# GroupNorm + attention: full static unroll of the row schedule, x transposed straight from the resident image, one DMA transpose for both probability halves, new load and statistics timing

A Trainium2 kernel in raw Bass, reviewed for correctness before it was run.

## The reference

~~~python
import numpy as np
import jax
import jax.numpy as jnp
def _softmax(x, axis=-1):
    return jax.nn.softmax(x, axis=axis)
def _gelu(x):
    return jax.nn.gelu(x, approximate=True)
def _silu(x):
    return jax.nn.silu(x)
def _sigmoid(x):
    return jax.nn.sigmoid(x)
def _layernorm(x, axis=-1, eps=1e-5):
    m = jnp.mean(x, axis=axis, keepdims=True)
    v = jnp.var(x, axis=axis, keepdims=True)
    return (x - m) / jnp.sqrt(v + eps)
def _scatter_add(tgt, idx, src, axis=0):
    return tgt.at[idx].add(src)
def _segment_sum(src, seg, n):
    return jax.ops.segment_sum(src, seg, n)
kernel_name = 'mk_conv_preact_d1_conv_nhwc128_6d1b78'
def setup_inputs(seed: int = 0):
    np.random.seed(seed)
    _w = jnp.asarray
    def _rec_inputs():
        import jax
        import jax.numpy as jnp
        _gk = jax.random.key(seed)
        x = -0.000125 + 0.9999 * jax.random.normal(jax.random.fold_in(_gk, 1), (16, 64, 256, 128), jnp.float32)
        return x
    x = _rec_inputs()
    def _L0_conv_setup():
        import jax, jax.numpy as jnp
        import numpy as np
        NUM_HEAD = 2
        key = jax.random.key(seed)
        k1, k2, k3 = jax.random.split(key, 3)
        B, G, L, C = (16, 64, 256, 128)
        x = jax.random.normal(k1, (B, G, L, C), dtype=jnp.float32)
        W_qkv = jax.random.normal(k2, (3 * C, C), dtype=jnp.float32) * C ** (-0.5)
        b_qkv = jax.random.normal(k3, (3 * C,), dtype=jnp.float32) * 0.02
        return {'x': x, 'W_qkv': W_qkv, 'b_qkv': b_qkv}
    _L0_conv_all = _L0_conv_setup()
    _L0_conv_in = {k: v for k, v in _L0_conv_all.items() if k in ('W_qkv', 'b_qkv', )}
    del _L0_conv_all
    return {
        "x": x,
        "L0_conv_W_qkv": _L0_conv_in["W_qkv"],
        "L0_conv_b_qkv": _L0_conv_in["b_qkv"],
    }
def reference(x, L0_conv_W_qkv, L0_conv_b_qkv):
    import jax
    import jax.numpy as jnp
    def _L0_conv_ref(x, W_qkv, b_qkv):
        import jax, jax.numpy as jnp
        import numpy as np
        NUM_HEAD = 2
        B, G, L, C = x.shape
        H = NUM_HEAD
        c = C // H
        scale = C ** 0.5
        qkv = jnp.einsum('bglc,dc->bgld', x, W_qkv) + b_qkv
        qkv = qkv.reshape(B, G, L, 3, H, c).transpose(3, 0, 1, 4, 2, 5)
        q, k, v = (qkv[0], qkv[1], qkv[2])
        score = jnp.einsum('bghlc,bghmc->bghlm', q, k) / scale
        score = jax.nn.softmax(score, axis=-1)
        out = jnp.einsum('bghlm,bghmc->bghlc', score, v)
        out = out.transpose(0, 1, 3, 2, 4).reshape(B, G, L, C)
        return out
    def _gn(v, G=32, eps=1e-5):
        B_, H_, W_, C_ = v.shape
        g = v.reshape(B_, H_, W_, G, C_ // G)
        m = jnp.mean(g, axis=(1, 2, 4), keepdims=True)
        s = jnp.var(g, axis=(1, 2, 4), keepdims=True)
        return ((g - m) / jnp.sqrt(s + eps)).reshape(v.shape)
    def _ln_c(v, eps=1e-6):
        m = jnp.mean(v, axis=-1, keepdims=True)
        s = jnp.var(v, axis=-1, keepdims=True)
        return (v - m) / jnp.sqrt(s + eps)
    def _ln_t(v, eps=1e-5):
        m = jnp.mean(v, axis=-1, keepdims=True)
        s = jnp.var(v, axis=-1, keepdims=True)
        return (v - m) / jnp.sqrt(s + eps)
    def _to_tokens(v):
        B_, H_, W_, C_ = v.shape
        return v.reshape(B_, H_ * W_, C_)
    def _from_tokens(t, like):
        return t.reshape(like.shape)
    x = x + _L0_conv_ref(_gn(x), L0_conv_W_qkv, L0_conv_b_qkv)
    return x
_drawn_inputs = setup_inputs
def setup_inputs(seed=0):
    import zlib
    import numpy as np
    out = dict(_drawn_inputs(seed))
    spreads = {}
    factors = {}
    for name, (base, spread) in spreads.items():
        noise = np.random.default_rng([zlib.crc32(name.encode()), seed]).standard_normal(out[name].shape)
        drawn = base * np.exp(spread * noise) if base else spread * noise
        out[name] = jnp.asarray(drawn.astype(out[name].dtype))
    for name, factor in factors.items():
        out[name] = (out[name] * factor).astype(out[name].dtype)
    return out
~~~

## The kernel before

This version passed the check below.

~~~python
import math
from contextlib import ExitStack
import concourse.bass as bass
from concourse import mybir
F32 = mybir.dt.float32
F32R = mybir.dt.float32r
F16 = mybir.dt.float16
I32 = mybir.dt.int32
ALU = mybir.AluOpType
ACT = mybir.ActivationFunctionType
AX = mybir.AxisListType
P = 128
UNROLL = 4
P_SCALE = 2.0 ** 15
V_TOP = 2.0 ** 14
EPS = 1e-5
def groupnorm_attention(nc: bass.Bass, x: bass.AP, w: bass.AP, b: bass.AP, out: bass.AP):
    IMAGES, ROWS, TOK, C = x.shape
    HEADS, GROUPS = 2, 32
    HC = C // HEADS
    GC = C // GROUPS
    J = TOK // P
    BLOCKS = IMAGES * ROWS
    LAST = BLOCKS - 1
    SCALE = 1.0 / math.sqrt(C)
    NORM_COUNT = ROWS * TOK * GC
    HALF_COUNT = ROWS * J * GC // 2
    assert C == P and J == 2 and ROWS * J * GC == 512 and BLOCKS % UNROLL == 0
    FINISH = 12
    STATS_FROM = ROWS - FINISH - GROUPS
    assert STATS_FROM % UNROLL == 0 and FINISH % UNROLL == 0
    X_AHEAD = 2
    MEASURE = "measure"
    LOADS = 4
    LB = ROWS // LOADS
    SETTLE = UNROLL
    LAG = STATS_FROM
    LOAD_ROWS = 2
    CHUNKS = ROWS // LOAD_ROWS
    QK, PAIR = HEADS * J * TOK, HEADS * J * J
    x_img = x.rearrange("n r (p j) c -> n p r (j c)", j=J)
    out_rows = out.rearrange("n r (p j) c -> (n r) p (j c)", j=J)
    with ExitStack() as ctx:
        def sb(name, shape, dt=F32):
            return ctx.enter_context(nc.sbuf_tensor(name, shape, dt))
        def bank(name):
            return ctx.enter_context(nc.psum_tensor(name, [P, 512], F32))
        def sem(name):
            return ctx.enter_context(nc.semaphore(name))
        image = sb("image", [P, 2, ROWS, J * C])
        x_ring = sb("x_ring", [P, 4, J * C])
        y_ring = sb("y_ring", [P, 4, J * C])
        xc = sb("xc", [P, 4, TOK])
        qk = sb("qk", [P, 2, 2, TOK])
        prob = sb("prob", [P, 2, QK])
        p_hi = sb("p_hi", [P, 2, QK], F16)
        p_lo = sb("p_lo", [P, 2, QK], F16)
        pt_hi = sb("pt_hi", [P, 4, PAIR, P], F16)
        pt_lo = sb("pt_lo", [P, 4, PAIR, P], F16)
        v_hi = sb("v_hi", [P, 4, J, HEADS, HC + 1], F16)
        v_lo = sb("v_lo", [P, 4, J, HEADS, HC + 1], F16)
        neg_max = sb("neg_max", [P, 2, HEADS, J])
        rsum = sb("rsum", [P, 2, J * HEADS])
        o_norm = sb("o_norm", [P, 2, J * HEADS, HC])
        ident = sb("ident", [P, P])
        w_in = sb("w_in", [P, 3, C])
        b_in = sb("b_in", [P, 3])
        w_t = sb("w_t", [P, 3, C])
        w_norm = sb("w_norm", [P, 2, 3, C])
        bound = sb("bound", [P, 3])
        v_scale = sb("v_scale", [P, 4])
        spread = sb("spread", [P, 2, P])
        vb_row = sb("vb_row", [P, C])
        vb_hi = sb("vb_hi", [P, C], F16)
        vb_split = sb("vb_split", [P, C], F16)
        half_ones = sb("half_ones", [P, P], F16)
        bn = sb("bn", [P, GROUPS, 2, 3])
        first_bn = sb("first_bn", [P, GROUPS, 2 * LOADS, 3])
        first_dev = sb("first_dev", [P, GROUPS, 2 * LOADS])
        st = sb("st", [P, 6, GROUPS])
        dev = sb("dev", [P, GROUPS, 2])
        wide = sb("wide", [P, 2, GROUPS, GC])
        norm = sb("norm", [P, 2, 2])
        mean_of = sb("mean_of", [P, P])
        var_of = sb("var_of", [P, P])
        xt_bank = bank("xt_bank")
        qk_bank = bank("qk_bank")
        v_bank = bank("v_bank")
        s_pair = [ctx.enter_context(nc.psum_tensor(f"s_pair{m}", [P, HEADS * 512], F32)) for m in range(2)]
        s_bank = [[s_pair[m][:, h * 512:(h + 1) * 512] for h in range(HEADS)] for m in range(2)]
        o_bank = bank("o_bank")
        o_view = o_bank[:, 0:J * HEADS * (HC + 1)].rearrange("p (a c) -> p a c", c=HC + 1)
        first_in = [sem(f"first_in{i}") for i in range(LOADS)]
        loaded = [sem(f"loaded{i}") for i in range(2)]
        ring_in = sem("ring_in")
        stored = [sem(f"stored{i}") for i in range(2)]
        hi_in = [sem(f"hi_in{i}") for i in range(2)]
        lo_in = [sem(f"lo_in{i}") for i in range(2)]
        xt_done = sem("xt_done")
        xc_done = sem("xc_done")
        qk_done = sem("qk_done")
        qkc_done = sem("qkc_done")
        v_done = sem("v_done")
        vhi_done = sem("vhi_done")
        vlo_done = sem("vlo_done")
        s_done = sem("s_done")
        max_done = sem("max_done")
        exp_done = sem("exp_done")
        phi_done = sem("phi_done")
        plo_done = sem("plo_done")
        pv_done = sem("pv_done")
        rsum_done = sem("rsum_done")
        o_done = sem("o_done")
        y_done = sem("y_done")
        bn_done = sem("bn_done")
        stat_step = sem("stat_step")
        stat_mm = sem("stat_mm")
        w_loaded = sem("w_loaded")
        const_done = sem("const_done")
        setup_dve = sem("setup_dve")
        setup_pe = sem("setup_pe")
        waited = sem("waited")
        STAT_STEPS = 23
        MEANS_READY, SQUARES_READY, RSTD_READY = 1, 7, 21
        STAT_AT = J * HEADS * (HC + 1)
        STAT_MM_AT = (0, 2, 6)
        STAT_OPS_AT = {0: ((1,),), 1: ((2,), (3,), (4,), (5,)), 2: ((6,), (7,)), 3: ((8, 9), (10,), (11,), (12,)),
                       4: ((13,), (14,), (15,), (16,)), 5: ((17,), (18,), (19,), (20,)), 6: ((21,),),
                       7: ((22,), (23,))}
        block = ctx.enter_context(nc.Block())
        def known_below(base, n):
            return isinstance(base, int) and base < n
        def landed(base, v):
            return base * 8 + 16 * (v // 2 + 1)
        def wait_apart(eng, what, count):
            eng.wait_ge(what, count).then_inc(waited, 1)
        def schedule(eng, order, share=None, bring=None):
            def step(base, first_row, u, par, row=None, what=None, coming=None):
                def run(lead, stage, *head):
                    v = u + lead
                    if isinstance(base, int) and not 0 <= base + v <= LAST:
                        return
                    if row is None:
                        at = (par, first_row + v)
                    else:
                        at = (par if 0 <= row + lead < ROWS else 1 - par, (row + lead) % ROWS)
                    stage(*head, base, v, at)
                def next_image(place):
                    if what is not None and (place == MEASURE) == (what[0] == MEASURE):
                        share(base, u, par, what, place)
                if coming is not None and u % LOAD_ROWS == 0 and bring is not None:
                    bring(base, u, *coming)
                order(run, next_image)
            def run_image(img, par, first, last):
                final = isinstance(img, int) and img + 2 >= IMAGES
                g = img * ROWS
                start = SETTLE
                if first:
                    start = 2 * UNROLL
                    for i in range(-2 * UNROLL, start):
                        if bring is not None and i >= 0:
                            for c in range(i, CHUNKS - LAG // LOAD_ROWS, start):
                                bring(None, 0, 1, 1, c * LOAD_ROWS)
                        step(i // UNROLL * UNROLL, i // UNROLL * UNROLL, i % UNROLL, par, None, None,
                             (1, 1, ROWS - LAG + i) if i >= 0 else None)
                else:
                    for i in range(SETTLE):
                        step(g + i // UNROLL * UNROLL, 0, i % UNROLL, par, i, None,
                             None if last else (img + 1, 1 - par, ROWS - LAG + i))
                with eng.Fori(0, (STATS_FROM - start) // UNROLL) as t:
                    for u in range(UNROLL):
                        step(t * UNROLL + g + start, t * UNROLL + start, u, par, None, None,
                             None if last else (img + 1, 1 - par, t * UNROLL + (ROWS - LAG + start + u), first))
                with eng.Fori(0, GROUPS // UNROLL) as t:
                    for u in range(UNROLL):
                        step(t * UNROLL + g + STATS_FROM, t * UNROLL + STATS_FROM, u, par, None,
                             None if last else (MEASURE, img + 1, t * UNROLL + u),
                             None if final else (img + 2, par, t * UNROLL + (STATS_FROM - LAG + u)))
                for i in range(FINISH):
                    row = ROWS - FINISH + i
                    step(g + row // UNROLL * UNROLL, 0, row % UNROLL, par, row,
                         None if last else ("finish", img + 1, i), None if final else (img + 2, par, row - LAG))
                if last:
                    for i in range(2 * UNROLL):
                        step(g + ROWS + i // UNROLL * UNROLL, 0, i % UNROLL, par, ROWS + i)
            run_image(0, 0, True, False)
            for img in range(1, IMAGES):
                run_image(img, img % 2, False, img == IMAGES - 1)
        @block.sync
        def _(sp):
            def transpose_high(base, v, at):
                if not known_below(base, 4 - v):
                    wait_apart(sp, pv_done, base + (v - 3))
                wait_apart(sp, phi_done, base + (v + 1))
                sp.dma_start_transpose(pt_hi[:, v % 4, :, :], p_hi[:, v % 2, :]).then_inc(hi_in[v % 2], 16)
            def transpose_low(base, v, at):
                wait_apart(sp, plo_done, base + (v + 1))
                sp.dma_start_transpose(pt_lo[:, v % 4, :, :], p_lo[:, v % 2, :]).then_inc(lo_in[v % 2], 16)
            def store(base, v, at):
                if v % 2:
                    return
                k = v % 4 // 2
                sp.wait_ge(y_done, base + (v + 2))
                sp.dma_start(out_rows[bass.ds(base + v, 2)].rearrange("r p c -> p r c"),
                             y_ring[:, 2 * k:2 * k + 2, :]).then_inc(stored[k], 16)
            sp.dma_start(w_in[:, :, :], w.rearrange("(t d) c -> d t c", d=P)).then_inc(w_loaded, 16)
            for t in range(3):
                sp.dma_start(b_in[:, t:t + 1], b[t * P:(t + 1) * P].rearrange("(d a) -> d a", a=1)).then_inc(w_loaded, 16)
            for part in range(LOADS):
                sp.dma_start(image[:, 0, part * LB:(part + 1) * LB, :],
                             x_img[0, :, part * LB:(part + 1) * LB, :]).then_inc(first_in[part], 16)
            def order(run, next_image):
                run(-2, transpose_low)
                run(-7, store)
                run(-1, transpose_high)
            schedule(sp, order)
            for k in range(2):
                sp.wait_ge(stored[k], 16 * BLOCKS // 4)
        @block.tensor
        def _(pe):
            def x_transpose(base, v, at):
                m = v % 4
                pe.wait_ge(ring_in, base + (v + 1))
                if not known_below(base, 1 - v):
                    pe.wait_ge(xc_done, base + v)
                for j in range(J):
                    mm = pe.transpose(xt_bank[:, j * P:(j + 1) * P], x_ring[:, m, j * C:(j + 1) * C], ident[:, :])
                mm.then_inc(xt_done, 1)
            def project_qk(base, v, at):
                pe.wait_ge(xc_done, base + (v + 1))
                if not known_below(base, 1 - v):
                    pe.wait_ge(qkc_done, base + v)
                for t in range(2):
                    mm = pe.matmul(qk_bank[:, t * TOK:(t + 1) * TOK], w_norm[:, at[0], t, :], xc[:, v % 4, :],
                                   start=True, stop=True)
                mm.then_inc(qk_done, 1)
            def project_v(base, v, at):
                if not known_below(base, 1 - v):
                    pe.wait_ge(vlo_done, base + v)
                pe.matmul(v_bank[:, 0:J * C], half_ones[:, :], vb_split[:, :].unsqueeze(1).broadcast_to([P, J, C]),
                          start=True, stop=False)
                for j in range(J):
                    mm = pe.matmul(v_bank[:, j * C:(j + 1) * C], xc[:, v % 4, j * P:(j + 1) * P],
                                   w_norm[:, at[0], 2, :], start=False, stop=(j == J - 1))
                mm.then_inc(v_done, 1)
            def scores(base, v, at):
                pe.wait_ge(qkc_done, base + (v + 1))
                if not known_below(base, 2 - v):
                    pe.wait_ge(exp_done, base + (v - 1))
                m = v % 2
                for a in range(J):
                    for h in range(HEADS):
                        c = slice(h * HC, (h + 1) * HC)
                        mm = pe.matmul(s_bank[m][h][:, a * TOK:(a + 1) * TOK], qk[c, m, 0, a * P:(a + 1) * P],
                                       qk[c, m, 1, :], start=True, stop=True)
                mm.then_inc(s_done, 1)
            def values(base, v, at):
                pe.wait_ge(hi_in[v % 2], landed(base, v))
                pe.wait_ge(lo_in[v % 2], landed(base, v))
                pe.wait_ge(vlo_done, base + (v + 1))
                if not known_below(base, 1 - v):
                    pe.wait_ge(o_done, base + v)
                m = v % 4
                for h in range(HEADS):
                    for a in range(J):
                        for j in range(J):
                            i = (h * J + a) * J + j
                            for n, (pp, vv) in enumerate(((pt_lo, v_hi), (pt_hi, v_lo), (pt_hi, v_hi))):
                                mm = pe.matmul(o_view[:, a * HEADS + h, :], pp[:, m, i, :], vv[:, m, j, h, :],
                                               start=(j == 0 and n == 0), stop=(j == J - 1 and n == 2))
                mm.then_inc(pv_done, 1)
            def statistics(n, part):
                if part == 0:
                    pe.wait_ge(stat_step, n + MEANS_READY)
                    pe.matmul(o_bank[:, STAT_AT:STAT_AT + GROUPS], mean_of[:, :], st[:, 0, :],
                              start=True, stop=True).then_inc(stat_mm, 1)
                elif part == 1:
                    pe.wait_ge(stat_step, n + SQUARES_READY)
                    pe.matmul(o_bank[:, STAT_AT:STAT_AT + GROUPS], var_of[:, :], st[:, 3, :], start=True, stop=True)
                    pe.transpose(o_bank[:, STAT_AT + GROUPS:STAT_AT + GROUPS + P],
                                 wide[:, 0, :, :].rearrange("p g c -> p (g c)"), ident[:, :]).then_inc(stat_mm, 1)
                else:
                    pe.wait_ge(stat_step, n + RSTD_READY)
                    pe.transpose(o_bank[:, STAT_AT:STAT_AT + P],
                                 wide[:, 1, :, :].rearrange("p g c -> p (g c)"), ident[:, :]).then_inc(stat_mm, 1)
            pe.wait_ge(const_done, 13)
            pe.wait_ge(setup_dve, 5)
            for t in range(3):
                pe.transpose(s_bank[0][0][:, t * P:(t + 1) * P], w_in[:, t, :], ident[:, :])
            for i in range(2):
                mm = pe.transpose(s_bank[0][1][:, i * P:(i + 1) * P], spread[:, i, :], ident[:, :])
            mm.then_inc(setup_pe, 1)
            for part in range(3):
                statistics(0, part)
            pe.wait_ge(stat_step, STAT_STEPS)
            def share(base, u, par, what, place):
                if what[0] == "finish" and what[2] in STAT_MM_AT:
                    pe.wait_ge(o_done, base + (u - 3))
                    statistics(what[1] * STAT_STEPS, STAT_MM_AT.index(what[2]))
            def order(run, next_image):
                run(0, scores)
                run(+1, project_qk)
                run(0, project_v)
                next_image(0)
                run(-3, values)
                run(+3, x_transpose)
            schedule(pe, order, share)
        @block.scalar
        def _(act):
            def x_copy(base, v, at):
                act.wait_ge(xt_done, base + (v + 1))
                if not known_below(base, 4 - v):
                    act.wait_ge(v_done, base + (v - 3))
                act.activation(xc[:, v % 4, :], xt_bank[:, 0:TOK], ACT.Identity,
                               bias=norm[:, at[0], 0:1]).then_inc(xc_done, 1)
            def qk_copy(base, v, at):
                act.wait_ge(qk_done, base + (v + 1))
                if not known_below(base, 2 - v):
                    act.wait_ge(s_done, base + (v - 1))
                for t in range(2):
                    ins = act.activation(qk[:, v % 2, t, :], qk_bank[:, t * TOK:(t + 1) * TOK], ACT.Identity,
                                         bias=b_in[:, t:t + 1])
                ins.then_inc(qkc_done, 1)
            def v_high(base, v, at):
                act.wait_ge(v_done, base + (v + 1))
                if not known_below(base, 4 - v):
                    act.wait_ge(pv_done, base + (v - 3))
                act.activation(v_hi[:, v % 4, :, :, 0:HC],
                               v_bank[:, 0:J * C].rearrange("p (j h c) -> p j h c", j=J, h=HEADS),
                               ACT.Copy).then_inc(vhi_done, 1)
            def exponent(h, base, v, at):
                m = v % 2
                if h == 0:
                    act.wait_ge(max_done, base + (v + 1))
                if h == 0 and not known_below(base, 2 - v):
                    act.wait_ge(plo_done, base + (v - 1))
                for a in range(J):
                    c = (h * J + a) * TOK
                    ins = act.activation(prob[:, m, c:c + TOK], s_bank[m][h][:, a * TOK:(a + 1) * TOK], ACT.Exp,
                                         bias=neg_max[:, m, h, a:a + 1])
                if h == HEADS - 1:
                    ins.then_inc(exp_done, 1)
            act.wait_ge(setup_dve, 16)
            def share(base, u, par, what, place):
                if what[0] == "finish" and what[2] == FINISH - X_AHEAD:
                    act.wait_ge(stat_step, (what[1] + 1) * STAT_STEPS)
            def order(run, next_image):
                next_image(0)
                run(-1, exponent, 0)
                run(-1, exponent, 1)
                run(+2, x_copy)
                run(+1, qk_copy)
                run(0, v_high)
            def bring(base, u, img, par, row, free=False):
                if not (free or base is None or known_below(base, LAG)):
                    act.wait_ge(y_done, base + (u + LOAD_ROWS - LAG))
                rows = bass.ds(row, LOAD_ROWS)
                act.dma_start(image[:, par, rows, :], x_img[img, :, rows, :]).then_inc(loaded[par], 16)
            schedule(act, order, share, bring)
        @block.vector
        def _(dve):
            def row_max(base, v, at):
                m = v % 2
                dve.wait_ge(s_done, base + (v + 1))
                if not known_below(base, 2 - v):
                    dve.wait_ge(exp_done, base + (v - 1))
                dve.tensor_reduce(neg_max[:, m, :, :].rearrange("p h a -> p (h a)"),
                                  s_pair[m][:, :].rearrange("p (b k) -> p b k", b=HEADS * J),
                                  AX.X, ALU.max, negate=True).then_inc(max_done, 1)
            def p_low(base, v, at):
                dve.wait_ge(phi_done, base + (v + 1))
                if not known_below(base, 2 - v):
                    dve.wait_ge(lo_in[v % 2], landed(base, v - 2))
                dve.scalar_tensor_tensor(out=p_lo[:, v % 2, :], in0=prob[:, v % 2, :], scalar=P_SCALE,
                                         in1=p_hi[:, v % 2, :], op0=ALU.mult,
                                         op1=ALU.subtract).then_inc(plo_done, 1)
            def v_low(base, v, at):
                dve.wait_ge(vhi_done, base + (v + 1))
                dve.tensor_tensor(v_lo[:, v % 4, :, :, 0:HC],
                                  v_bank[:, 0:J * C].rearrange("p (j h c) -> p j h c", j=J, h=HEADS),
                                  v_hi[:, v % 4, :, :, 0:HC], ALU.subtract).then_inc(vlo_done, 1)
            def sums(base, v, at):
                dve.wait_ge(pv_done, base + (v + 1))
                dve.reciprocal(rsum[:, v % 2, :], o_view[:, :, HC]).then_inc(rsum_done, 1)
            def divide(base, v, at):
                m = v % 2
                dve.wait_ge(rsum_done, base + (v + 1))
                if not known_below(base, 2 - v):
                    dve.wait_ge(y_done, base + (v - 1))
                dve.scalar_tensor_tensor(out=o_norm[:, m, :, :], in0=o_view[:, :, 0:HC], scalar=v_scale[:, 2:3],
                                         in1=rsum[:, m, :].unsqueeze(2).broadcast_to([P, J * HEADS, HC]),
                                         op0=ALU.mult, op1=ALU.mult).then_inc(o_done, 1)
            def measure(group, par):
                dve.bn_stats(bn[:, bass.ds(group, 1), :, :].rearrange("p g a b -> p (g a b)"),
                             image[:, par, :, :].rearrange("p r (j c) -> p (r j) c", j=J)[:, :, bass.ds(group * GC, GC)]
                             ).then_inc(bn_done, 1)
            def measure_first(part, group):
                ins = dve.bn_stats(first_bn[:, group, 2 * part:2 * part + 2, :].rearrange("p a b -> p (a b)"),
                                   image[:, 0, part * LB:(part + 1) * LB, :].rearrange(
                                       "p r (j c) -> p (r j) c", j=J)[:, :, group * GC:(group + 1) * GC])
                if part == LOADS - 1:
                    ins.then_inc(bn_done, 1)
            def statistics(n, images, par, k, parts, bn, dev):
                if k > 1:
                    dve.wait_ge(stat_step, n + (k - 1))
                if k == 1:
                    dve.wait_ge(bn_done, (images + 1) * GROUPS)
                    ins = dve.tensor_reduce(st[:, 0, :], bn[:, :, :, 1], AX.X, ALU.add)
                elif k == 2:
                    dve.wait_ge(stat_mm, images * 3 + 1)
                    ins = dve.tensor_scalar(st[:, 1, :], o_bank[:, STAT_AT:STAT_AT + GROUPS], 2.0 / parts, None, ALU.mult)
                elif k == 3:
                    ins = dve.tensor_tensor(dev[:, :, :], bn[:, :, :, 1],
                                            st[:, 1, :].unsqueeze(2).broadcast_to([P, GROUPS, parts]), ALU.subtract)
                elif k == 4:
                    ins = dve.tensor_tensor(dev[:, :, :], dev[:, :, :], dev[:, :, :], ALU.mult)
                elif k == 5:
                    ins = dve.scalar_tensor_tensor(out=dev[:, :, :], in0=dev[:, :, :], scalar=HALF_COUNT * 2.0 / parts,
                                                   in1=bn[:, :, :, 2], op0=ALU.mult, op1=ALU.add)
                elif k == 6:
                    ins = dve.tensor_reduce(st[:, 3, :], dev[:, :, :], AX.X, ALU.add)
                elif k == 7:
                    ins = dve.tensor_scalar(wide[:, 0, :, :], st[:, 1, :].unsqueeze(2).broadcast_to([P, GROUPS, GC]),
                                            -1.0, None, ALU.mult)
                elif k == 8:
                    dve.wait_ge(stat_mm, images * 3 + 2)
                    ins = dve.tensor_scalar(st[:, 4, :], o_bank[:, STAT_AT:STAT_AT + GROUPS], EPS, None, ALU.add)
                elif k == 9:
                    ins = dve.tensor_copy(norm[:, par, 0:1], o_bank[:, STAT_AT + GROUPS:STAT_AT + GROUPS + 1])
                elif k == 10:
                    ins = dve.tensor_scalar(st[:, 2, :].bitcast(I32), st[:, 4, :].bitcast(I32), 1, None,
                                            ALU.logical_shift_right)
                elif k == 11:
                    ins = dve.tensor_scalar(st[:, 5, :].bitcast(I32), st[:, 2, :].bitcast(I32), -1.0,
                                            float(0x5F3759DF), ALU.mult, ALU.add)
                elif k in (12, 15, 18):
                    ins = dve.tensor_tensor(st[:, 2, :], st[:, 5, :], st[:, 5, :], ALU.mult)
                elif k in (13, 16, 19):
                    ins = dve.scalar_tensor_tensor(out=st[:, 2, :], in0=st[:, 2, :], scalar=-0.5,
                                                   in1=st[:, 4, :], op0=ALU.mult, op1=ALU.mult)
                elif k in (14, 17, 20):
                    ins = dve.scalar_tensor_tensor(out=st[:, 5, :], in0=st[:, 2, :], scalar=1.5,
                                                   in1=st[:, 5, :], op0=ALU.add, op1=ALU.mult)
                elif k == 21:
                    ins = dve.tensor_copy(wide[:, 1, :, :], st[:, 5, :].unsqueeze(2).broadcast_to([P, GROUPS, GC]))
                elif k == 22:
                    dve.wait_ge(stat_mm, images * 3 + 3)
                    ins = dve.tensor_copy(norm[:, par, 1:2], o_bank[:, STAT_AT:STAT_AT + 1])
                else:
                    assert k == STAT_STEPS
                    ins = dve.tensor_scalar(w_norm[:, par, :, :], w_t[:, :, :], norm[:, par, 1:2], None, ALU.mult)
                ins.then_inc(stat_step, 1)
            n = [0]
            def chain(ins):
                n[0] += 1
                ins.then_inc(setup_dve, 1)
                dve.wait_ge(setup_dve, n[0])
            dve.wait_ge(w_loaded, 64)
            chain(dve.tensor_scalar(w_in[:, 0, :], w_in[:, 0, :], SCALE, None, ALU.mult))
            dve.tensor_reduce(bound[:, 0:1], w_in[:, 2, :], AX.X, ALU.add, apply_absolute_value=True)
            chain(dve.tensor_reduce(bound[:, 1:2], b_in[:, 2:3], AX.X, ALU.add, apply_absolute_value=True))
            chain(dve.tensor_scalar(bound[:, 2:3], bound[:, 0:1], math.sqrt(NORM_COUNT), bound[:, 1:2],
                                    ALU.mult, ALU.add))
            dve.wait_ge(const_done, 4)
            chain(dve.tensor_scalar(spread[:, 0, :], mean_of[:, :], 0.0, bound[:, 2:3], ALU.mult, ALU.add))
            chain(dve.tensor_scalar(spread[:, 1, :], mean_of[:, :], 0.0, b_in[:, 2:3], ALU.mult, ALU.add))
            dve.wait_ge(setup_pe, 1)
            chain(dve.tensor_reduce(v_scale[:, 0:1], s_bank[0][1][:, 0:P], AX.X, ALU.max))
            chain(dve.tensor_scalar(v_scale[:, 0:1], v_scale[:, 0:1], 2.0 ** -60, None, ALU.max))
            chain(dve.tensor_scalar(v_scale[:, 1:2].bitcast(I32), v_scale[:, 0:1].bitcast(I32), 0x7F800000, None,
                                    ALU.bitwise_and))
            chain(dve.tensor_scalar(v_scale[:, 2:3], v_scale[:, 1:2], 1.0 / V_TOP, None, ALU.mult))
            chain(dve.reciprocal(v_scale[:, 3:4], v_scale[:, 2:3]))
            chain(dve.tensor_copy(w_t[:, 0:2, :], s_bank[0][0][:, 0:2 * P].rearrange("p (t c) -> p t c", t=2)))
            chain(dve.tensor_scalar(w_t[:, 2, :], s_bank[0][0][:, 2 * P:3 * P], v_scale[:, 3:4], None, ALU.mult))
            chain(dve.tensor_scalar(vb_row[:, :], s_bank[0][1][:, P:2 * P], v_scale[:, 3:4], None, ALU.mult))
            chain(dve.tensor_copy(vb_hi[:, :], vb_row[:, :]))
            chain(dve.tensor_tensor(vb_split[:, :], vb_row[:, :], vb_hi[:, :], ALU.subtract))
            chain(dve.tensor_scalar(b_in[:, 0:1], b_in[:, 0:1], SCALE, None, ALU.mult))
            chain(dve.tensor_copy(vb_split[0:P // 2, :], vb_hi[0:P // 2, :]))
            assert n[0] == 17
            for part in range(LOADS):
                dve.wait_ge(first_in[part], 16)
                for group in range(GROUPS):
                    measure_first(part, group)
            for k in range(1, STAT_STEPS + 1):
                statistics(0, 0, 0, k, 2 * LOADS, first_bn, first_dev)
            dve.wait_ge(stat_step, STAT_STEPS)
            def share(base, u, par, what, place):
                if what[0] == MEASURE:
                    if u == 0:
                        dve.wait_ge(loaded[1 - par], (what[1] - 1 + par) * (8 * CHUNKS)
                                    + (1 - par) * (16 * CHUNKS))
                    measure(what[2], 1 - par)
                elif what[0] == "finish":
                    ops = STAT_OPS_AT.get(what[2], ())
                    if place < len(ops):
                        for k in ops[place]:
                            statistics(what[1] * STAT_STEPS, what[1], 1 - par, k, 2, bn, dev)
                    elif place == 0 and what[2] == FINISH - X_AHEAD:
                        dve.wait_ge(stat_step, (what[1] + 1) * STAT_STEPS)
            def order(run, next_image):
                run(-2, p_low)
                run(-4, sums)
                next_image(0)
                run(-1, v_low)
                next_image(1)
                run(-4, divide)
                next_image(2)
                run(0, row_max)
                next_image(3)
                next_image(MEASURE)
            schedule(dve, order, share)
        @block.gpsimd
        def _(pool):
            def p_high(base, v, at):
                if not known_below(base, 2 - v):
                    wait_apart(pool, hi_in[v % 2], landed(base, v - 2))
                    wait_apart(pool, plo_done, base + (v - 1))
                wait_apart(pool, exp_done, base + (v + 1))
                pool.tensor_scalar(p_hi[:, v % 2, :], prob[:, v % 2, :], P_SCALE, 1.0, ALU.mult,
                                   ALU.mult).then_inc(phi_done, 1)
            def refill(base, v, at):
                par, row = at
                if not known_below(base, 4 - v):
                    wait_apart(pool, xt_done, base + (v - 3))
                pool.tensor_copy(x_ring[:, v % 4, :],
                                 image[:, par, bass.ds(row, 1), :].rearrange("p a c -> p (a c)")).then_inc(ring_in, 1)
            def finish(base, v, at):
                par, row = at
                m = v % 4
                pool.wait_ge(o_done, base + (v + 1))
                if not known_below(base, 4 - v):
                    pool.wait_ge(stored[m // 2], base * 4 + 16 * (v // 4))
                pool.tensor_tensor(y_ring[:, m, :], image[:, par, bass.ds(row, 1), :].rearrange("p a c -> p (a c)"),
                                   o_norm[:, v % 2, :, :].rearrange("p a c -> p (a c)"), ALU.add).then_inc(y_done, 1)
            pool.memset(ident[:, :], 0.0).then_inc(const_done, 1)
            pool.memset(mean_of[:, :], 1.0 / (2 * P)).then_inc(const_done, 1)
            pool.memset(var_of[:, :], 1.0 / NORM_COUNT).then_inc(const_done, 1)
            pool.wait_ge(const_done, 3)
            pool.affine_select(out=ident[:, :], in_=ident[:, :], compare_op=ALU.not_equal, fill=1.0, base=0,
                               pattern=[[-1, P]], channel_multiplier=1).then_inc(const_done, 1)
            for m in range(4):
                pool.memset(v_hi[:, m, :, :, HC:HC + 1], 1.0).then_inc(const_done, 1)
                pool.memset(v_lo[:, m, :, :, HC:HC + 1], 0.0).then_inc(const_done, 1)
            pool.memset(half_ones[:, :], 2.0 / P).then_inc(const_done, 1)
            pool.wait_ge(first_in[0], 16)
            def order(run, next_image):
                run(0, p_high)
                run(+6, refill)
                run(-4, finish)
            schedule(pool, order)
_INS = ["x", "L0_conv_W_qkv", "L0_conv_b_qkv"]
def kernel(**inputs):
    import numpy as _np
    import concourse.bacc as _bacc
    from concourse import mybir as _mybir
    from concourse.bass_utils import run_bass_kernel_spmd as _run
    nc = _bacc.Bacc("TRN2", target_bir_lowering=False, num_devices=1)
    arrays, args = {}, []
    for name in _INS:
        a = _np.ascontiguousarray(inputs[name])
        arrays[f"in_{name}_dram"] = a
        args.append(nc.dram_tensor(f"in_{name}_dram", a.shape, _mybir.dt.from_np(a.dtype), kind="ExternalInput").ap())
    shape = inputs["x"].shape
    args.append(nc.dram_tensor("out_0_dram", shape, _mybir.dt.float32, kind="ExternalOutput").ap())
    groupnorm_attention(nc, *args)
    r = _run(nc, [arrays], core_ids=[0])
    return r.results[0]["out_0_dram"]
~~~

## The change

The change replaces the dynamic row loops with one static walk over all 1024 blocks. Every engine derives its image, row, statistics work and prefetch from the block number. It removes the GpSimd refill copy and its ring, so TensorE transposes x directly from the resident image. The high and low fp16 probability halves share one buffer, which a single DMA transpose moves. Loads start 8 rows behind, the next image is measured over 40 rows, and its statistics finish over 16 rows.

~~~diff
--- before.py
+++ after.py
@@ -25,10 +25,10 @@
     SCALE = 1.0 / math.sqrt(C)
     NORM_COUNT = ROWS * TOK * GC
     HALF_COUNT = ROWS * J * GC // 2
     assert C == P and J == 2 and ROWS * J * GC == 512 and BLOCKS % UNROLL == 0
-    FINISH = 12
-    STATS_FROM = ROWS - FINISH - GROUPS
+    FINISH = 16
+    STATS_FROM = 8
     assert STATS_FROM % UNROLL == 0 and FINISH % UNROLL == 0
     X_AHEAD = 2
     MEASURE = "measure"
     LOADS = 4
@@ -47,17 +47,16 @@
             return ctx.enter_context(nc.psum_tensor(name, [P, 512], F32))
         def sem(name):
             return ctx.enter_context(nc.semaphore(name))
         image = sb("image", [P, 2, ROWS, J * C])
-        x_ring = sb("x_ring", [P, 4, J * C])
         y_ring = sb("y_ring", [P, 4, J * C])
         xc = sb("xc", [P, 4, TOK])
         qk = sb("qk", [P, 2, 2, TOK])
         prob = sb("prob", [P, 2, QK])
-        p_hi = sb("p_hi", [P, 2, QK], F16)
-        p_lo = sb("p_lo", [P, 2, QK], F16)
-        pt_hi = sb("pt_hi", [P, 4, PAIR, P], F16)
-        pt_lo = sb("pt_lo", [P, 4, PAIR, P], F16)
+        p_both = sb("p_both", [P, 2, 2, QK], F16)
+        p_hi, p_lo = p_both[:, :, 0, :], p_both[:, :, 1, :]
+        pt_both = sb("pt_both", [P, 4, 2 * PAIR, P], F16)
+        pt_hi, pt_lo = pt_both[:, :, 0:PAIR, :], pt_both[:, :, PAIR:2 * PAIR, :]
         v_hi = sb("v_hi", [P, 4, J, HEADS, HC + 1], F16)
         v_lo = sb("v_lo", [P, 4, J, HEADS, HC + 1], F16)
         neg_max = sb("neg_max", [P, 2, HEADS, J])
         rsum = sb("rsum", [P, 2, J * HEADS])
@@ -91,12 +90,10 @@
         o_bank = bank("o_bank")
         o_view = o_bank[:, 0:J * HEADS * (HC + 1)].rearrange("p (a c) -> p a c", c=HC + 1)
         first_in = [sem(f"first_in{i}") for i in range(LOADS)]
         loaded = [sem(f"loaded{i}") for i in range(2)]
-        ring_in = sem("ring_in")
         stored = [sem(f"stored{i}") for i in range(2)]
-        hi_in = [sem(f"hi_in{i}") for i in range(2)]
-        lo_in = [sem(f"lo_in{i}") for i in range(2)]
+        both_in = [sem(f"both_in{i}") for i in range(2)]
         xt_done = sem("xt_done")
         xc_done = sem("xc_done")
         qk_done = sem("qk_done")
         qkc_done = sem("qkc_done")
@@ -120,83 +117,62 @@
         setup_dve = sem("setup_dve")
         setup_pe = sem("setup_pe")
         waited = sem("waited")
         STAT_STEPS = 23
+        MEASURE_ROWS = ROWS - FINISH - STATS_FROM
         MEANS_READY, SQUARES_READY, RSTD_READY = 1, 7, 21
         STAT_AT = J * HEADS * (HC + 1)
-        STAT_MM_AT = (0, 2, 6)
-        STAT_OPS_AT = {0: ((1,),), 1: ((2,), (3,), (4,), (5,)), 2: ((6,), (7,)), 3: ((8, 9), (10,), (11,), (12,)),
-                       4: ((13,), (14,), (15,), (16,)), 5: ((17,), (18,), (19,), (20,)), 6: ((21,),),
-                       7: ((22,), (23,))}
+        STAT_MM_AT = (0, 4, 11)
+        STAT_OPS_AT = {0: ((1,),), 1: ((2,), (3,)), 2: ((4,), (5,)), 3: ((6,), (7,)), 5: ((8, 9), (10,)),
+                       6: ((11,), (12,)), 7: ((13,), (14,)), 8: ((15,), (16,)), 9: ((17,), (18,)),
+                       10: ((19,), (20,), (21,)), 12: ((22,), (23,))}
         block = ctx.enter_context(nc.Block())
         def known_below(base, n):
             return isinstance(base, int) and base < n
         def landed(base, v):
             return base * 8 + 16 * (v // 2 + 1)
         def wait_apart(eng, what, count):
             eng.wait_ge(what, count).then_inc(waited, 1)
         def schedule(eng, order, share=None, bring=None):
-            def step(base, first_row, u, par, row=None, what=None, coming=None):
+            def step(i):
+                img, row = divmod(i, ROWS)
+                par = img % 2
+                what = coming = None
+                if 0 <= img < IMAGES - 1 and 0 <= row - STATS_FROM < MEASURE_ROWS:
+                    group = (row - STATS_FROM) * GROUPS // MEASURE_ROWS
+                    if group != (row - STATS_FROM - 1) * GROUPS // MEASURE_ROWS:
+                        what = (MEASURE, img + 1, group)
+                elif 0 <= img < IMAGES - 1 and row >= ROWS - FINISH:
+                    what = ("finish", img + 1, row - (ROWS - FINISH))
+                if 0 <= img < IMAGES - 1 and row < LAG:
+                    coming = (img + 1, 1 - par, ROWS - LAG + row)
+                elif 0 <= img < IMAGES - 2 and row >= LAG:
+                    coming = (img + 2, par, row - LAG)
                 def run(lead, stage, *head):
-                    v = u + lead
-                    if isinstance(base, int) and not 0 <= base + v <= LAST:
-                        return
-                    if row is None:
-                        at = (par, first_row + v)
-                    else:
-                        at = (par if 0 <= row + lead < ROWS else 1 - par, (row + lead) % ROWS)
-                    stage(*head, base, v, at)
+                    v = i + lead
+                    if 0 <= v <= LAST:
+                        stage(*head, 0, v, (v // ROWS % 2, v % ROWS))
                 def next_image(place):
                     if what is not None and (place == MEASURE) == (what[0] == MEASURE):
-                        share(base, u, par, what, place)
-                if coming is not None and u % LOAD_ROWS == 0 and bring is not None:
-                    bring(base, u, *coming)
+                        share(0, i, par, what, place)
+                if bring is not None:
+                    if 0 <= i < 2 * UNROLL:
+                        for c in range(i, CHUNKS - LAG // LOAD_ROWS, 2 * UNROLL):
+                            bring(i, 1, 1, c * LOAD_ROWS)
+                    if coming is not None and row % LOAD_ROWS == 0:
+                        bring(i, *coming)
                 order(run, next_image)
-            def run_image(img, par, first, last):
-                final = isinstance(img, int) and img + 2 >= IMAGES
-                g = img * ROWS
-                start = SETTLE
-                if first:
-                    start = 2 * UNROLL
-                    for i in range(-2 * UNROLL, start):
-                        if bring is not None and i >= 0:
-                            for c in range(i, CHUNKS - LAG // LOAD_ROWS, start):
-                                bring(None, 0, 1, 1, c * LOAD_ROWS)
-                        step(i // UNROLL * UNROLL, i // UNROLL * UNROLL, i % UNROLL, par, None, None,
-                             (1, 1, ROWS - LAG + i) if i >= 0 else None)
-                else:
-                    for i in range(SETTLE):
-                        step(g + i // UNROLL * UNROLL, 0, i % UNROLL, par, i, None,
-                             None if last else (img + 1, 1 - par, ROWS - LAG + i))
-                with eng.Fori(0, (STATS_FROM - start) // UNROLL) as t:
-                    for u in range(UNROLL):
-                        step(t * UNROLL + g + start, t * UNROLL + start, u, par, None, None,
-                             None if last else (img + 1, 1 - par, t * UNROLL + (ROWS - LAG + start + u), first))
-                with eng.Fori(0, GROUPS // UNROLL) as t:
-                    for u in range(UNROLL):
-                        step(t * UNROLL + g + STATS_FROM, t * UNROLL + STATS_FROM, u, par, None,
-                             None if last else (MEASURE, img + 1, t * UNROLL + u),
-                             None if final else (img + 2, par, t * UNROLL + (STATS_FROM - LAG + u)))
-                for i in range(FINISH):
-                    row = ROWS - FINISH + i
-                    step(g + row // UNROLL * UNROLL, 0, row % UNROLL, par, row,
-                         None if last else ("finish", img + 1, i), None if final else (img + 2, par, row - LAG))
-                if last:
-                    for i in range(2 * UNROLL):
-                        step(g + ROWS + i // UNROLL * UNROLL, 0, i % UNROLL, par, ROWS + i)
-            run_image(0, 0, True, False)
-            for img in range(1, IMAGES):
-                run_image(img, img % 2, False, img == IMAGES - 1)
+            for i in range(-2 * UNROLL, BLOCKS + 2 * UNROLL):
+                step(i)
         @block.sync
         def _(sp):
-            def transpose_high(base, v, at):
+            def transpose_both(base, v, at):
                 if not known_below(base, 4 - v):
                     wait_apart(sp, pv_done, base + (v - 3))
                 wait_apart(sp, phi_done, base + (v + 1))
-                sp.dma_start_transpose(pt_hi[:, v % 4, :, :], p_hi[:, v % 2, :]).then_inc(hi_in[v % 2], 16)
-            def transpose_low(base, v, at):
                 wait_apart(sp, plo_done, base + (v + 1))
-                sp.dma_start_transpose(pt_lo[:, v % 4, :, :], p_lo[:, v % 2, :]).then_inc(lo_in[v % 2], 16)
+                sp.dma_start_transpose(pt_both[:, v % 4, :, :],
+                                       p_both[:, v % 2, :, :].rearrange("p s k -> p (s k)")).then_inc(both_in[v % 2], 16)
             def store(base, v, at):
                 if v % 2:
                     return
                 k = v % 4 // 2
@@ -209,23 +185,21 @@
             for part in range(LOADS):
                 sp.dma_start(image[:, 0, part * LB:(part + 1) * LB, :],
                              x_img[0, :, part * LB:(part + 1) * LB, :]).then_inc(first_in[part], 16)
             def order(run, next_image):
-                run(-2, transpose_low)
+                run(-2, transpose_both)
                 run(-7, store)
-                run(-1, transpose_high)
             schedule(sp, order)
             for k in range(2):
                 sp.wait_ge(stored[k], 16 * BLOCKS // 4)
         @block.tensor
         def _(pe):
             def x_transpose(base, v, at):
-                m = v % 4
-                pe.wait_ge(ring_in, base + (v + 1))
+                par, row = at
                 if not known_below(base, 1 - v):
                     pe.wait_ge(xc_done, base + v)
                 for j in range(J):
-                    mm = pe.transpose(xt_bank[:, j * P:(j + 1) * P], x_ring[:, m, j * C:(j + 1) * C], ident[:, :])
+                    mm = pe.transpose(xt_bank[:, j * P:(j + 1) * P], image[:, par, row, j * C:(j + 1) * C], ident[:, :])
                 mm.then_inc(xt_done, 1)
             def project_qk(base, v, at):
                 pe.wait_ge(xc_done, base + (v + 1))
                 if not known_below(base, 1 - v):
@@ -254,10 +228,9 @@
                         mm = pe.matmul(s_bank[m][h][:, a * TOK:(a + 1) * TOK], qk[c, m, 0, a * P:(a + 1) * P],
                                        qk[c, m, 1, :], start=True, stop=True)
                 mm.then_inc(s_done, 1)
             def values(base, v, at):
-                pe.wait_ge(hi_in[v % 2], landed(base, v))
-                pe.wait_ge(lo_in[v % 2], landed(base, v))
+                pe.wait_ge(both_in[v % 2], landed(base, v))
                 pe.wait_ge(vlo_done, base + (v + 1))
                 if not known_below(base, 1 - v):
                     pe.wait_ge(o_done, base + v)
                 m = v % 4
@@ -350,11 +323,11 @@
                 run(-1, exponent, 1)
                 run(+2, x_copy)
                 run(+1, qk_copy)
                 run(0, v_high)
-            def bring(base, u, img, par, row, free=False):
-                if not (free or base is None or known_below(base, LAG)):
-                    act.wait_ge(y_done, base + (u + LOAD_ROWS - LAG))
+            def bring(i, img, par, row):
+                if i >= LAG:
+                    act.wait_ge(y_done, i + LOAD_ROWS - LAG)
                 rows = bass.ds(row, LOAD_ROWS)
                 act.dma_start(image[:, par, rows, :], x_img[img, :, rows, :]).then_inc(loaded[par], 16)
             schedule(act, order, share, bring)
         @block.vector
@@ -369,9 +342,9 @@
                                   AX.X, ALU.max, negate=True).then_inc(max_done, 1)
             def p_low(base, v, at):
                 dve.wait_ge(phi_done, base + (v + 1))
                 if not known_below(base, 2 - v):
-                    dve.wait_ge(lo_in[v % 2], landed(base, v - 2))
+                    dve.wait_ge(both_in[v % 2], landed(base, v - 2))
                 dve.scalar_tensor_tensor(out=p_lo[:, v % 2, :], in0=prob[:, v % 2, :], scalar=P_SCALE,
                                          in1=p_hi[:, v % 2, :], op0=ALU.mult,
                                          op1=ALU.subtract).then_inc(plo_done, 1)
             def v_low(base, v, at):
@@ -487,9 +460,9 @@
                 statistics(0, 0, 0, k, 2 * LOADS, first_bn, first_dev)
             dve.wait_ge(stat_step, STAT_STEPS)
             def share(base, u, par, what, place):
                 if what[0] == MEASURE:
-                    if u == 0:
+                    if what[2] == 0:
                         dve.wait_ge(loaded[1 - par], (what[1] - 1 + par) * (8 * CHUNKS)
                                     + (1 - par) * (16 * CHUNKS))
                     measure(what[2], 1 - par)
                 elif what[0] == "finish":
@@ -514,19 +487,13 @@
         @block.gpsimd
         def _(pool):
             def p_high(base, v, at):
                 if not known_below(base, 2 - v):
-                    wait_apart(pool, hi_in[v % 2], landed(base, v - 2))
+                    wait_apart(pool, both_in[v % 2], landed(base, v - 2))
                     wait_apart(pool, plo_done, base + (v - 1))
                 wait_apart(pool, exp_done, base + (v + 1))
                 pool.tensor_scalar(p_hi[:, v % 2, :], prob[:, v % 2, :], P_SCALE, 1.0, ALU.mult,
                                    ALU.mult).then_inc(phi_done, 1)
-            def refill(base, v, at):
-                par, row = at
-                if not known_below(base, 4 - v):
-                    wait_apart(pool, xt_done, base + (v - 3))
-                pool.tensor_copy(x_ring[:, v % 4, :],
-                                 image[:, par, bass.ds(row, 1), :].rearrange("p a c -> p (a c)")).then_inc(ring_in, 1)
             def finish(base, v, at):
                 par, row = at
                 m = v % 4
                 pool.wait_ge(o_done, base + (v + 1))
@@ -543,12 +510,10 @@
             for m in range(4):
                 pool.memset(v_hi[:, m, :, :, HC:HC + 1], 1.0).then_inc(const_done, 1)
                 pool.memset(v_lo[:, m, :, :, HC:HC + 1], 0.0).then_inc(const_done, 1)
             pool.memset(half_ones[:, :], 2.0 / P).then_inc(const_done, 1)
-            pool.wait_ge(first_in[0], 16)
             def order(run, next_image):
                 run(0, p_high)
-                run(+6, refill)
                 run(-4, finish)
             schedule(pool, order)
 _INS = ["x", "L0_conv_W_qkv", "L0_conv_b_qkv"]
 def kernel(**inputs):
~~~

## The check

The check is the build for the chip, then a run in the instruction-level simulator with its race detector on. The run must end, and the outputs must be finite and agree with the reference within bounds. The ways it can end:

A. it passes
B. a data race: two accesses to the same memory (SBUF, PSUM or DRAM) that nothing orders, a PSUM bank conflict among them
C. a semaphore race: a wait that different increments can meet, or an increment or clear that is not ordered with a wait and can change what the wait sees
D. deadlock or hang: instructions wait on each other for ever, whether the build finds the cycle, the simulator stops, or the run times out
E. NaN or inf turns up in an output or on the way
F. wrong values: finite, but they differ from the reference by more than the check allows
G. a read of memory that was never written or still holds another tile's data, or an access out of bounds
H. the build refuses the kernel: no space, an operand or instruction that the hardware rules do not allow, or a check of the builder such as low-precision accumulation
I. the chip stops the program with an error

## The review, before the run

**Image reads on TensorE (least trusted).** `x_transpose` now reads `image[:, par, row, ...]` with no load wait of its own.
- Image 0: PE passes `pe.wait_ge(stat_step, STAT_STEPS)`, and DVE reached that only after all four `first_in` waits.
- Image n+1: its first transpose is at row 61 of image n. At row 48 PE has already waited `stat_step, n + MEANS_READY`. That follows `bn_done`, which follows DVE's `loaded` wait at group 0.

The dropped `pool.wait_ge(first_in[0], 16)` is covered too, because `finish` waits `o_done`.

**Loads over live rows.** With LAG = 8, rows r and r+1 of image n+2 are brought at i = 64n+r+8. The wait is `y_done >= i-6 = 64n+r+2`, so both old rows are finished. For the tail, rows 56+row are brought at row 0..7 of the next image and wait for 64(n+1)+row-6, which is exact. `y_done` also follows the PE transpose of that row. Image 1 gets 28 early chunks plus 4 tail chunks. That is 32×16 = 512, equal to the wait `(1 - par) * (16 * CHUNKS)`. Image 2 waits 2×256 = 512 and image 3 waits 1024, both correct. No later load of the same parity can be issued before that wait passes.

**Measurement.** `(row-8)*32//40` rises by 0 or 1 from 0 to 31. The predecessor of row 8 gives -1, so group 0 fires. There are 32 `bn_done` increments per image, against `(images + 1) * GROUPS`.

**Statistics in `o_bank`.**
- PE parts run at finish steps 0, 4 and 11. DVE produces steps 1, 7 and 21 by finish steps 0, 3 and 10.
- DVE reads the bank only at k=2, 8, 9 and 22, all in place 0. Place 0 lies after `sums` (pv_done) and before `divide` (o_done).
- PE's next write, whether `values` or a statistics matmul, waits for that divide, so there is no bank overlap.
- An intervening `start=True` in `values` clears bits and not data, as the Trainium skill's PSUM page says.
- k=23 lands at finish step 12. ScalarE waits at step 14, exactly where `x_copy` first touches the next image.

**Merged transpose.**
- The source is [128, 2048] and the destination is [128, 16, 128]. Blocks 0–7 are high and 8–15 low, matching the `pt_hi`/`pt_lo` slices.
- SP waits `phi_done` and `plo_done`, plus `pv_done >= v-3` for the four-deep destination.
- `p_high` and `p_low` both wait `both_in` for v-2 before rewriting.
- The transpose for v+2 needs `plo_done(v+2)`, which needs `both_in(v)` complete. Each parity semaphore therefore has one DMA in flight, and `landed` = 16·(v//2+1) is unambiguous.
- Alignment, 2-byte dtype and partition count satisfy the DMA page of the Trainium skill. A builder limit on the doubled width is the remaining doubt.

**Deadlock.** ScalarE at step i waits for finish(i-7), which is at pool step i-3.
- That pool step first does p_high(i-3), which needs ScalarE step i-2 and SP step i-3.
- finish(i-7) itself needs DVE step i-3 and PE step i-4.

SP's store at step s needs finish(s-6), at pool step s-2, which needs ScalarE step s-1 and SP step s-2. p_high(v) needs transpose(v-2) at SP step v, which needs p_low(v-2), the first operation of DVE step v. DVE's load wait at row 8 needs DMAs issued by ScalarE at row 6, and for image 1 also some issued at row 7. Every dependency goes to an earlier or already reachable point, so there is no cycle.

**Ends.** Steps run from -8 to 1031. The last store (v=1022) falls at step 1029. Each `stored` semaphore totals 256×16 = 4096, which equals the final wait. Conditions on `img` suppress statistics and loads outside the valid range.

**Space, leftovers, numerics.** Dropping `x_ring` frees SBUF, and no reference to `ring_in`, `hi_in` or `lo_in` remains. Integer arguments to `bass.ds` were already used in the static steps. The arithmetic is unchanged. Unrolling raises the instruction count but not the executed work.

Chances: A 82%, B 5%, C 2%, D 4%, E 1%, F 2%, G 1%, H 3%, I 0%.

Forecast: A

## The result

The version passed the check. It also gave the right result on a Trainium2 chip.

## Why

**Resident image read by TensorE.** `x_transpose` no longer waits for a ring; it reads `image[:, par, row, j * C:(j + 1) * C]`.
- For image 0, PE first passes `pe.wait_ge(stat_step, STAT_STEPS)`. DVE produces those steps only after all four `first_in` waits.
- For image n+1, the stage has lead +3, so row 0 is transposed at row 61 of image n. At row 48, PE has waited for `n + MEANS_READY`. That follows `bn_done`, which follows DVE's `loaded` wait.
- PE's waits on DVE's per-row semaphores cover the load too, from row 9 on: `project_v` of row 9 waits for `v_low` of row 8, which DVE issues in row 9, after its `loaded` wait. A lead that put the transpose at row 8 or earlier would run ahead of all these waits (not run).

**Loads over rows still in use.** ScalarE waits `act.wait_ge(y_done, i + LOAD_ROWS - LAG)`, which is i - 6.
- At i = 64n + r + 8 it overwrites rows r and r + 1 of image n. The count 64n + r + 2 means exactly that both are finished.
- `finish` also follows that row's transpose, through the chain of projections, scores and values.
- Without `LOAD_ROWS` the wait would be met while row r + 1 could still be awaiting the final add.

**Load counts.** Image 1 gets 28 early chunks and 4 tail chunks. That makes 32 × 16 = 512, the full count in DVE's wait. Many loads share `loaded[par]`, but only the total is waited for.

**The `loaded` wait and progress.** DVE waits for loads at the end of row 8, and ScalarE issues the last of them at the start of row 6, or of row 7 for image 1. To get to row 6, ScalarE needs at most DVE's row 5: `v_high` of row 5 needs `project_v`, which needs `v_low` of row 4. To get to row 7 it needs at most DVE's row 6 in the same way. So no cycle forms.

**Merged transpose.** One semaphore per parity is enough because the next transpose on it waits for `plo_done` of v + 2. That `p_low` waited for `both_in` of v. One DMA is therefore in flight per semaphore, and `landed` is 16·(v//2 + 1). The same `both_in` wait stands in front of `p_high`, so the high half is not rewritten while the DMA reads it. The destination is protected by `pv_done`, `base + (v - 3)`, for four slots.

**Statistics in `o_bank`.** PE writes them at finish steps 0, 4 and 11, and DVE reads them at 1, 5 and 12, in place 0.
- That place stands after `sums`, which waited for PE's `values`. It stands before `divide`, whose `o_done` PE needs before its next write to the bank.
- The one-step gap matters. In DVE code order, place 0 comes before `divide` of the same step. In PE code order, the wait on `o_done` for that divide comes before the statistics matmul.
- If step 22 were moved to finish step 11, DVE would wait in place 0 for `stat_mm`. PE would wait for the divide behind that place, and neither would move (not run).

**Readiness of the next image.** Step 23 comes at finish step 12. ScalarE waits at `FINISH - X_AHEAD` = 14, where `x_copy` with lead +2 first handles the next image.

**What is not settled.** No run with a part left out is shown, so each ordering above rests on reading the code. The pass confirms that they hold together, not that each wait is needed. No error margin or time is shown, so whether the change is faster is open.

## On a chip

Transposing DMAs from two streams can corrupt each other without an error, which the Trainium skill's page "DMA: Bandwidth & Descriptors" reports as measured on trn2. The code issues every DMA transpose from the `sync` engine, so it has one such stream. The reported chip result was right, though one result does not show every timing.

## The review in hindsight

The review was right, with A at 82%. The deciding step was the search for what replaced the removed ring wait. It found that "At row 48 PE has already waited `stat_step, n + MEANS_READY`" and that this leads back to the `loaded` wait. The count of `y_done` against the rows being overwritten closed the other likely race, and the placing of bank reads between `sums` and `divide` closed the PSUM one.

Two points were thinner than the rest. "DVE's load wait at row 8 needs DMAs issued by ScalarE at row 6" compares step numbers without tracing what ScalarE needs from DVE to reach row 6. Tracing it gives DVE row 5 at most, or row 6 for the loads of image 1 issued at row 7, so the conclusion holds. "A builder limit on the doubled width is the remaining doubt" could not be closed from the code, and the build accepted the width.

## What to carry to other kernels

When a staging buffer and its semaphore are removed, trace each former reader back to another wait that covers the original producer, and check this at the first trip and at the change from one image to the next. When two DMAs are merged into one, check that every writer of either half waits for the merged completion and that only one transfer per semaphore is in flight, unless only the total is waited for. When work is moved to other steps of a software pipeline, check the order inside a step as well: here a matmul's result must be read at least one step later, because the matmul waits for work that follows the reading place.
